# A change to a kernel

A Trainium2 kernel in raw Bass. Each change is traced through the code before it is run; then its result is given, and at the end why.

## The inputs

From the reference program:

~~~python
kernel_name = 'mk_prb_d1_jaxref_r8_0b5f7f'
~~~

The reference program's inputs, by name, type and shape:

~~~text
L0_attn_x: float32 [16, 256, 128]
L0_attn_Wqkv: float32 [128, 384]
L0_attn_bqkv: float32 [384]
L0_attn_Wout: float32 [128, 128]
L0_attn_bout: float32 [128]
L0_attn_omega: float32 [2, 16, 8, 32]
L0_attn_quad_nodes: float32 [2]
L0_attn_quad_weights: float32 [2]
L0_ffn_gamma_x: float32 [128]
L0_ffn_gamma_slot: float32 [128]
L0_ffn_slot_embeds: float32 [8, 64, 128]
L0_ffn_w1: float32 [128, 512]
L0_ffn_w2: float32 [512, 128]
~~~

## The kernel

This version passes the check below. Parts that the changes do not touch are left out, as marked.

~~~python
from contextlib import ExitStack
import concourse.bass as bass
from concourse import mybir
F32 = mybir.dt.float32
F32R = mybir.dt.float32r
F16 = mybir.dt.float16
BF16 = mybir.dt.bfloat16
ALU = mybir.AluOpType
ACT = mybir.ActivationFunctionType
AX_X = mybir.AxisListType.X
B, T, C = 16, 256, 128
HEADS, HD = 16, 8
R, M = 2, 32
PAIRS = HEADS // 2
GROUPS = 2
GP = PAIRS // GROUPS
TILES = T // 128
SLOTS = 512
NCH = SLOTS // 128
HID = 512
MCH = HID // 128
LN_EPS = 1e-5
NORM_FLOOR = 1e-24
DEN_FLOOR = 1e-6
CLIP = 20.0
LN_EXP = "natural_log_exp_and_others"
def count(b, per, extra):
    i, u = b
    if isinstance(i, int):
        return (2 * i + u) * per + extra
    return i * (2 * per) + (u * per + extra)
def landed(b, extra):
    i, u = b
    return i * 16 + 16 * extra
def after(eng, sem, value):
    if isinstance(value, int) and value <= 0:
        return
    eng.wait_ge(sem, value)
def hold(eng, sem, value):
    if isinstance(value, int) and value <= 0:
        return
    eng.wait_ge(sem, value)
    eng.nop(nofuse=True)
def step(b, k):
    i, u = b
    u += k
    return (i + u // 2, u % 2)
def run_rows(eng, row):
    for u in range(2):
        row((0, u), u == 0, True, True)
    with eng.Fori(1, B // 2 - 1) as i:
        for u in range(2):
            row((i, u), False, True, True)
    for u in range(2):
        row((B // 2 - 1, u), False, u == 0, False)
def build(nc, x, Wqkv, bqkv, Wout, bout, omega, nodes, weights, gamma_x, gamma_slot, slot_embeds,
          w1, w2, out):
    with ExitStack() as ctx:
        def sb(name, shape, dt=F32):
            return ctx.enter_context(nc.sbuf_tensor(name, shape, dt))
        def pb(name, shape):
            return ctx.enter_context(nc.psum_tensor(name, shape, F32))
        def sem(name):
            return ctx.enter_context(nc.semaphore(name))
        ident = sb("ident", [128, 128])
        ident16 = sb("ident16", [128, 128], F16)
        neg_ident = sb("neg_ident", [128, 128], BF16)
# ... lines 68 to 84 left out
        se_hi = sb("se_hi", [128, SLOTS], F32R)
        se_lo = sb("se_lo", [128, SLOTS], F32R)
        node_c = sb("node_c", [128, 1])
        weight_c = sb("weight_c", [128, 1])
        weight_pos = sb("weight_pos", [128, 1])
        node_b = sb("node_b", [32, R])
# ... lines 91 to 120 left out
        s_mask = sb("s_mask", [128, 2, 4, 128])
        sd_hi = sb("sd_hi", [128, 2, 4, 128], F32R)
        sd_lo = sb("sd_lo", [128, 2, 4, 128], F32R)
# ... lines 124 to 130 left out
        maxima = sb("maxima", [128, 6], BF16)
# ... lines 132 to 146 left out
        x01 = pb("x01", [128, 2, 512])
        x23 = pb("x23", [128, 2, 512])
# ... lines 149 to 152 left out
        d_feat = sem("d_feat")
# ... lines 154 to 178 left out
        se_t = sem("se_t")
        se_h = sem("se_h")
# ... lines 181 to 207 left out
        stk_ok = sem("stk_ok")
        ft_ok = sem("ft_ok")
        cl_ok = sem("cl_ok")
        fe_ok = sem("fe_ok")
        scd_ok = sem("scd_ok")
        sco_ok = sem("sco_ok")
        sm_ok = sem("sm_ok")
        sdh_ok = sem("sdh_ok")
        sdl_ok = sem("sdl_ok")
        soh_ok = sem("soh_ok")
        sol_ok = sem("sol_ok")
        cx_ok = sem("cx_ok")
        cs_ok = sem("cs_ok")
        nd_ok = sem("nd_ok")
        rd_ok = sem("rd_ok")
        at_ok = sem("at_ok")
        wo_ok = sem("wo_ok")
        lg_ok = sem("lg_ok")
        mx_ok = sem("mx_ok")
        sh_ok = sem("sh_ok")
        ed_ok = sem("ed_ok")
        ec_ok = sem("ec_ok")
        sl_ok = sem("sl_ok")
        slr_ok = sem("slr_ok")
        slv_ok = sem("slv_ok")
        slt_ok = sem("slt_ok")
        slh_ok = sem("slh_ok")
        sll_ok = sem("sll_ok")
        hd_ok = sem("hd_ok")
# ... lines 237 to 243 left out
        VE, VL, VY, VT, SS, SM, SL, SY, ST_, NQ, NM, NL, NY, NT, CS, CT_ = range(16)
        block = ctx.enter_context(nc.Block())
        @block.sync
        def _(sp):
            def load_x(b, off, w_xn, w_xr):
                after(sp, xn_ok, w_xn)
                after(sp, xr_ok, w_xr)
                sp.dma_start(xin[:, b[1], :, :],
                             x[bass.ds(off, T), :].rearrange("(j p) c -> p j c", p=128)).then_inc(d_x[b[1]], 16)
            def store(b, off, w_o2):
                after(sp, o2_ok, w_o2)
                sp.dma_start(out[bass.ds(off, T), :].rearrange("(j p) c -> p j c", p=128),
                             out_sb[:, b[1], :, :]).then_inc(d_out[b[1]], 16)
            def spread(dst, src, n):
                return sp.dma_start(dst[:, :], src.rearrange("(a n) -> a n", a=1).broadcast_to([dst.shape[0], n]))
            load_x((0, 0), 0, 0, 0)
            sp.dma_start(wqkv_f[:, :], Wqkv).then_inc(d_qkv, 16)
            sp.wait_ge(om_zero, 1)
            for hl in range(4):
                for r in range(R):
                    src = omega[r].rearrange("(g q) d m -> q d g m", q=4)[hl]
                    dst = omega_f[8 * hl:8 * hl + 8, :, :].rearrange("d (g u) f -> d g u f", u=2)[
                        :, :, hl // 2, 64 * (hl % 2) + 32 * r:64 * (hl % 2) + 32 * r + 32]
                    sp.dma_start(dst, src).then_inc(d_om, 16)
            load_x((0, 1), T, 0, 0)
            spread(gs_bc, gamma_slot, C).then_inc(d_se, 16)
            sp.dma_start(se_rows[:, :, :], slot_embeds.rearrange("(c p) d -> p c d", p=128)).then_inc(d_se, 16)
            sp.dma_start(w1_f[:, :], w1).then_inc(d_w1, 16)
            spread(bout_bc, bout, C).then_inc(d_bo, 16)
            sp.dma_start(w2_sb[:, :, :], w2.rearrange("(c p) d -> p c d", p=128)).then_inc(d_late, 16)
            wv = Wout.rearrange("(g q u d) n -> g u q d n", g=2, q=4, u=2)
            for g in range(GROUPS):
                for u in range(2):
                    a = 64 * g + 32 * u
                    sp.dma_start(wout_sb[a:a + 32, :], wv[g, u]).then_inc(d_late, 16)
            for u in range(2):
                load_x((1, u), (2 + u) * T, 1 + u, 1 + u)
# ... lines 281 to 292 left out
            for u in range(2):
                sp.wait_ge(d_out[u], 8 * B)
        LATE = 1 + 4
        @block.gpsimd
        def _(pool):
# ... lines 298 to 306 left out
            pool.tensor_copy(ident16[:, :], ident[:, :])
            pool.tensor_scalar(neg_ident[:, :], ident[:, :], -1.0, None, ALU.mult).then_inc(pool_id, 1)
            pool.memset(qf[:, :, :, :], 0.0)
            pool.memset(xg[:, :, :, C:C + 1], 1.0)
# ... lines 311 to 319 left out
            def residual(b):
                hold(pool, d_x[b[1]], landed(b, 1))
                hold(pool, o1_ok, count(b, 1, -1))
                pool.tensor_tensor(xres[:, b[1], :, :], xin[:, b[1], :, :],
                                   bout_bc[:, :].rearrange("p (a c) -> p a c", a=1).broadcast_to([128, TILES, C]),
                                   ALU.add).then_inc(xr_ok, 1)
            def squares(b):
                hold(pool, qkvs_ok, count(b, 1, 1))
                pool.tensor_tensor(qk_sq[:, :, :], qkv[:, :, 0:256], qkv[:, :, 0:256], ALU.mult).then_inc(sq_ok, 1)
            def placed(vz, b, j, q):
                a = 4 * b[1] + 2 * j
                return vz[:, a:a + 2, q, :].rearrange("p g (u c) -> p g u c", c=32)[:, :, 0:2, 8 * q:8 * q + 8]
            def v_of(j, q):
                return qkv[:, j, 256:384].rearrange("p (g q u d) -> p g q u d", g=2, q=4, u=2)[:, :, q]
            def place_v_high(b):
                hold(pool, qkvs_ok, count(b, 1, 1))
                hold(pool, cx_ok, count(b, 8, -8))
                for j in range(TILES):
                    for q in range(GP):
                        last = pool.tensor_copy(placed(vz_hi, b, j, q), v_of(j, q))
                last.then_inc(vzh_ok, 1)
            def place_v_low(b):
                hold(pool, vzh_ok, count(b, 1, 1))
                for j in range(TILES):
                    for q in range(GP):
                        last = pool.tensor_tensor(placed(vz_lo, b, j, q), v_of(j, q),
                                                  placed(vz_hi, b, j, q).bitcast(F32), ALU.subtract)
                last.then_inc(vz_ok, 1)
            def qk_apply(b):
                hold(pool, qk_nw, count(b, 3, 3))
                rn = small[:, NT, :].rearrange("p (j h a) -> p j h a", j=2, a=1).broadcast_to([128, 2, 32, HD])
                pool.tensor_tensor(qk_n[:, :, :].rearrange("p j (h d) -> p j h d", d=HD),
                                   qkv[:, :, 0:256].rearrange("p j (h d) -> p j h d", d=HD), rn,
                                   ALU.mult).then_inc(qkn_ok, 1)
            def stack_low(b):
                hold(pool, sthi_ok, count(b, 1, 1))
                hold(pool, qkn_ok, count(b, 1, 1))
                pool.tensor_tensor(stack[:, :, 1, :], qk_n[:, :, :].rearrange("p j (h d) -> p (j h) d", d=32),
                                   stack[:, :, 0, :], ALU.subtract).then_inc(stlo_ok, 1)
            def diag_low(b, p):
                hold(pool, sdh_ok, count(b, 8, p + 1))
                hold(pool, sm_ok, count(b, 8, p + 1))
                hold(pool, cx_ok, count(b, 8, p - 1))
                pool.tensor_tensor(sd_lo[:, p % 2, :, :], s_mask[:, p % 2, :, :],
                                   sd_hi[:, p % 2, :, :].bitcast(F32), ALU.subtract).then_inc(sdl_ok, 1)
            pool.wait_ge(d_bo, 16)
            residual((0, 0))
# ... lines 367 to 371 left out
            def row(b, first, nxt, nxt2):
                b1 = step(b, 1)
                for s in range(8):
                    if s == 2 and nxt:
                        squares(b1)
                    if s == 4 and nxt:
                        qk_apply(b1)
                    if s == 5 and nxt:
                        stack_low(b1)
                    diag_low(b, s)
                    if s == 2 and nxt:
                        residual(b1)
                        place_v_high(b1)
                    if s == 5 and nxt:
                        place_v_low(b1)
            run_rows(pool, row)
        @block.scalar
        def _(act):
            def ln_exp(src, log, y, w, done, got):
                nc.scalar.activation(small[:, log, 0:w], small[:, src, 0:w], ACT.Ln).then_inc(done, 1)
                after(act, done, got)
                nc.scalar.activation(small[:, y, 0:w], small[:, log, 0:w], ACT.Exp, scale=-0.5).then_inc(done, 1)
            def ln_root(b):
                after(act, ln_s, count(b, 3, 3))
                ln_exp(VE, VL, VY, 2, ln_a, count(b, 2, 1))
            def sum_squares(b):
                after(act, xn_ok, count(b, 1, 1))
                for j in range(TILES):
                    last = nc.scalar.activation(junk[:, j, :], xn[:, j, :], ACT.Square,
                                                accum_out=small[:, SS, j:j + 1])
                last.then_inc(ss_ok, 1)
            def rms_root(b):
                after(act, ss_cl, count(b, 1, 1))
                ln_exp(SM, SL, SY, 2, rms_a, count(b, 2, 1))
            def xt_high(b):
                after(act, tr_ok, count(b, 1, 1))
                nc.scalar.activation(xt_hi[:, b[1], :], x01[:, 0, :], ACT.Copy).then_inc(xth_ok, 1)
            def qk_root(b):
                after(act, red_ok, count(b, 2, 2))
                ln_exp(NM, NL, NY, 64, qk_a, count(b, 2, 1))
            def stack_high(b):
                after(act, qkn_ok, count(b, 1, 1))
                after(act, stt_ok, count(b, 2, 0))
                for q in (0, 2):
                    last = nc.scalar.activation(stack[:, :, q, :],
                                                qk_n[:, :, :].rearrange("p j (h d) -> p (j h) d", d=32), ACT.Copy)
                last.then_inc(sthi_ok, 1)
            def k_stack(b):
                after(act, stt_ok, count(b, 2, 2))
                nc.scalar.activation(stack_t[:, b[1], 1, :], x3h[0:96, :], ACT.Copy).then_inc(stk_ok, 1)
            def feature_exp(b, p):
                after(act, cl_ok, count(b, 8, p + 1))
                after(act, scd_ok, count(b, 8, p - 3))
                nc.scalar.activation(kf[:, p % 4, :], arg[:, p % 2, T:2 * T], ACT.Exp, bias=f_bias[:, 0:1])
                for h in range(2):
                    a = slice(64 * h, 64 * h + 64)
                    last = nc.scalar.activation(qf[a, p % 4, h, :], arg[a, p % 2, 0:T], ACT.Exp, bias=f_bias[a, 0:1])
                last.then_inc(fe_ok, 1)
            def off_high(b, p):
                after(act, sco_ok, count(b, 8, p + 1))
                after(act, cx_ok, count(b, 8, p - 1))
                nc.scalar.activation(so_hi[:, p % 2, :, :], p_off[:, 0:256], ACT.Copy).then_inc(soh_ok, 1)
            def diag_high(b, p):
                after(act, sm_ok, count(b, 8, p + 1))
                after(act, cx_ok, count(b, 8, p - 1))
                nc.scalar.activation(sd_hi[:, p % 2, :, :], s_mask[:, p % 2, :, :], ACT.Copy).then_inc(sdh_ok, 1)
            def ctx_copy(b, g):
                after(act, cx_ok, count(b, 8, 4 * g + 4))
                after(act, nd_ok, count(b, 2, g))
                nc.scalar.activation(ctx_sb[:, :], p_ctx[:, :, :, :], ACT.Copy).then_inc(cs_ok, 1)
            def dispatch_exp(b):
                after(act, sh_ok, count(b, 2, 1))
                nc.scalar.activation(disp[:, :, :], x01[:, :, :], ACT.Exp).then_inc(ed_ok, 1)
            def combine_exp(b):
                after(act, sh_ok, count(b, 2, 2))
                nc.scalar.activation(comb_t[:, :, :], x23[:, :, :], ACT.Exp).then_inc(ec_ok, 1)
            def slots_high(b):
                after(act, slt_ok, count(b, 1, 1))
                nc.scalar.activation(slot_hi[:, :], x01[:, 0, :], ACT.Copy).then_inc(slh_ok, 1)
            def gelu(b):
                for half, bank in enumerate((x01, x23)):
                    after(act, hd_ok, count(b, 2, half + 1))
                    nc.scalar.activation(hid_t[:, 2 * half:2 * half + 2, :], bank[:, :, :],
                                         ACT.Gelu).then_inc(ge_ok, 1)
                nc.scalar.preload_act_table_set(LN_EXP)
            def proc_copy(b):
                after(act, pr_ok, count(b, 1, 1))
                nc.scalar.activation(proc[:, :, 0:C], x23[:, 1, :], ACT.Copy).then_inc(prs_ok, 1)
            def spread(dst, src, n):
                return act.dma_start(dst[:, :], src.rearrange("(a n) -> a n", a=1).broadcast_to([dst.shape[0], n]))
            spread(gx_bc, gamma_x, C).then_inc(d_rows, 16)
            spread(bqkv_bc, bqkv, 3 * C).then_inc(d_rows, 16)
            spread(node_b, nodes, R).then_inc(d_feat, 16)
            for dst, src in ((node_c, nodes), (weight_c, weights)):
                for h in range(2):
                    act.dma_start(dst[64 * h:64 * h + 64, :],
                                  src.rearrange("(r m n) -> r m n", m=1, n=1).broadcast_to([R, M, 1])
                                  ).then_inc(d_feat, 16)
            b0, b1 = (0, 0), (0, 1)
            nc.scalar.preload_act_table_set(LN_EXP)
            ln_root(b0)
            sum_squares(b0)
            rms_root(b0)
            xt_high(b0)
            act.wait_ge(f_in, 1)
            nc.scalar.activation(om_scale[:, :], node_b2[:, :], ACT.Sqrt)
            nc.scalar.activation(coef[:, :], weight_pos[:, :], ACT.Sqrt).then_inc(f_root, 1)
# ... lines 479 to 483 left out
            act.wait_ge(d_se, 32)
            for c in range(NCH):
                last = nc.scalar.activation(junk[:, c, :], se_rows[:, c, :], ACT.Square,
                                            accum_out=small[:, CS, c:c + 1])
            last.then_inc(se_ss, 1)
            stack_high(b0)
            act.wait_ge(se_cl, 1)
            nc.scalar.activation(small[:, CT_, 4:8], small[:, CT_, 0:4], ACT.Ln).then_inc(se_a, 1)
            act.wait_ge(se_a, 1)
            nc.scalar.activation(small[:, CT_, 8:12], small[:, CT_, 4:8], ACT.Exp, scale=-0.5).then_inc(se_a, 1)
            sum_squares(b1)
            k_stack(b0)
            rms_root(b1)
            act.wait_ge(f_ok, 1)
            act.wait_ge(vz_const, 1)
            feature_exp(b0, 0)
            act.wait_ge(se_t, 1)
            nc.scalar.activation(se_hi[:, :], x01[:, 0, :], ACT.Copy).then_inc(se_h, 1)
            def row(b, first, nxt, nxt2):
                b1, b2, bp = step(b, 1), step(b, 2), step(b, -1)
                for s in range(8):
                    if s == 1 and nxt:
                        xt_high(b1)
                    if s == 1 and not first:
                        proc_copy(bp)
                    if s == 4:
                        dispatch_exp(b)
                    if s == 5:
                        ctx_copy(b, 0)
                    if s == 6:
                        slots_high(b)
                        if nxt:
                            k_stack(b1)
                    off_high(b, s)
                    if s < 7:
                        feature_exp(b, s + 1)
                    elif nxt:
                        feature_exp(b1, 0)
                    diag_high(b, s)
                    if s == 0 and not first:
                        ctx_copy(bp, 1)
                    if s == 1 and nxt2:
                        ln_root(b2)
                    if s == 2 and nxt:
                        qk_root(b1)
                    if s == 4:
                        combine_exp(b)
                        if nxt:
                            stack_high(b1)
                    if s == 5 and nxt2:
                        sum_squares(b2)
                    if s == 6 and nxt2:
                        rms_root(b2)
                    if s == 7:
                        gelu(b)
# ... lines 539 to 543 left out
        def _(dve):
            def newton(src, y, t, w, done, base, extra):
                ys, ts = small[:, y, 0:w], small[:, t, 0:w]
                nc.vector.scalar_tensor_tensor(ts, ys, -0.5, ys, ALU.mult, ALU.mult).then_inc(done, 1)
                after(dve, done, count(base, 3, extra - 2))
                nc.vector.tensor_tensor(ts, ts, small[:, src, 0:w], ALU.mult).then_inc(done, 1)
                after(dve, done, count(base, 3, extra - 1))
                nc.vector.scalar_tensor_tensor(ts, ts, 1.5, ys, ALU.add, ALU.mult).then_inc(done, 1)
                after(dve, done, count(base, 3, extra))
            def ln_stats(b):
                after(dve, d_x[b[1]], landed(b, 1))
                for j in range(TILES):
                    last = nc.vector.bn_stats(bn6[:, j, :], xin[:, b[1], j, :])
                last.then_inc(ln_s, 1)
                hold(dve, ln_s, count(b, 3, 1))
                for j in range(TILES):
                    last = nc.vector.bn_aggr(mv[:, j, :], bn6[:, j, :])
                last.then_inc(ln_s, 1)
                after(dve, ln_s, count(b, 3, 2))
                nc.vector.tensor_scalar(small[:, VE, 0:2], mv[:, :, 1], LN_EPS, None, ALU.add).then_inc(ln_s, 1)
            def ln_apply(b):
                after(dve, ln_a, count(b, 2, 2))
                after(dve, ln_s, count(b, 3, 3))
                newton(VE, VY, VT, 2, ln_n, b, 3)
                after(dve, tr_ok, count(b, 1, 0))
                for j in range(TILES):
                    last = nc.vector.tensor_scalar(xn[:, j, :], xin[:, b[1], j, :], mv[:, j, 0:1],
                                                   small[:, VT, j:j + 1], ALU.subtract, ALU.mult)
                last.then_inc(xn_ok, 1)
            def ss_floor(b):
                after(dve, ss_ok, count(b, 1, 1))
                nc.vector.tensor_scalar(small[:, SM, 0:2], small[:, SS, 0:2], NORM_FLOOR, None,
                                        ALU.max).then_inc(ss_cl, 1)
            def rms_apply(b):
                after(dve, rms_a, count(b, 2, 2))
                after(dve, ss_cl, count(b, 1, 1))
                newton(SM, SY, ST_, 2, rms_n, b, 3)
                after(dve, sl_ok, count(b, 1, -1))
                for j in range(TILES):
                    last = nc.vector.scalar_tensor_tensor(xg[:, b[1], j, 0:C], xn[:, j, :], small[:, ST_, j:j + 1],
                                                          gx_rt[:, :], ALU.mult, ALU.mult)
                last.then_inc(xg_ok, 1)
            def xt_low(b):
                after(dve, xth_ok, count(b, 1, 1))
                nc.vector.tensor_tensor(xt_lo[:, b[1], :], x01[:, 0, :], xt_hi[:, b[1], :].bitcast(F32),
                                        ALU.subtract).then_inc(xtl_ok, 1)
            def qkv_bias(b):
                after(dve, vz_ok, count(b, 1, 0))
                after(dve, qkn_ok, count(b, 1, 0))
                for j in range(TILES):
                    after(dve, qkv_ok, count(b, 2, j + 1))
                    last = nc.vector.tensor_tensor(qkv[:, j, :], x01[:, j, 0:384], bqkv_bc[:, :], ALU.add)
                last.then_inc(qkvs_ok, 1)
            def qk_norms(b):
                after(dve, sq_ok, count(b, 1, 1))
                nc.vector.tensor_reduce(small[:, NQ, :], qk_sq[:, :, :].rearrange("p j (h d) -> p (j h) d", d=HD),
                                        AX_X, ALU.add).then_inc(red_ok, 1)
                after(dve, red_ok, count(b, 2, 1))
                nc.vector.tensor_scalar(small[:, NM, :], small[:, NQ, :], NORM_FLOOR, None,
                                        ALU.max).then_inc(red_ok, 1)
            def qk_newton(b):
                after(dve, qk_a, count(b, 2, 2))
                after(dve, red_ok, count(b, 2, 2))
                newton(NM, NY, NT, 64, qk_nw, b, 3)
            def q_stack(b):
                after(dve, stt_ok, count(b, 2, 1))
                nc.vector.tensor_copy(stack_t[:, b[1], 0, :], x2h[0:96, :]).then_inc(stq_ok, 1)
            def clip_arg(b, p):
                after(dve, ft_ok, count(b, 8, p + 1))
                after(dve, fe_ok, count(b, 8, p - 1))
                nc.vector.tensor_scalar(arg[:, p % 2, :], p_feat[:, :], f_low[:, 0:1], f_high[:, 0:1], ALU.max,
                                        ALU.min).then_inc(cl_ok, 1)
            def mask(b, p):
                after(dve, scd_ok, count(b, 8, p + 1))
                after(dve, sdl_ok, count(b, 8, p - 1))
                nc.vector.tensor_tensor(s_mask[:, p % 2, :, :], p_diag[:, :, :],
                                        causal[:, :].rearrange("p (a t) -> p a t", a=1).broadcast_to([128, 4, 128]),
                                        ALU.mult).then_inc(sm_ok, 1)
            def off_low(b, p):
                after(dve, soh_ok, count(b, 8, p + 1))
                after(dve, cx_ok, count(b, 8, p - 1))
                nc.vector.tensor_tensor(so_lo[:, p % 2, :, :], p_off[:, 0:256],
                                        so_hi[:, p % 2, :, :].bitcast(F32), ALU.subtract).then_inc(sol_ok, 1)
            def ctx_gather(b, g):
                after(dve, cs_ok, count(b, 2, g + 1))
                for u in range(2):
                    a, h = 64 * g + 32 * u, slice(T * u, T * u + T)
                    nc.vector.tensor_copy(num[a:a + 32, :], ctx_sb[32 * u:32 * u + 32, h])
                    last = nc.vector.tensor_scalar(den[a:a + 32, :], ctx_sb[64 + 32 * u:96 + 32 * u, h], DEN_FLOOR,
                                                   None, ALU.max)
                last.then_inc(nd_ok, 1)
            def ctx_norm(b):
                after(dve, nd_ok, count(b, 2, 2))
                nc.vector.reciprocal(rden[:, :], den[:, :]).then_inc(rd_ok, 1)
                after(dve, rd_ok, count(b, 1, 1))
                after(dve, wo_ok, count(b, 1, 0))
                nc.vector.tensor_tensor(attn_t[:, :], num[:, :], rden[:, :], ALU.mult).then_inc(at_ok, 1)
            def token_maxima(b):
                after(dve, lg_ok, count(b, 2, 1))
                nc.vector.tensor_reduce(maxima[:, 4:6], x01[:, :, :], AX_X, ALU.max)
            def slot_maxima(b):
                after(dve, lg_ok, count(b, 2, 2))
                nc.vector.tensor_reduce(maxima[:, 0:4], x23[:, :, :].rearrange("p a (c t) -> p (a c) t", t=T),
                                        AX_X, ALU.max).then_inc(mx_ok, 1)
            def slots_norm(b):
                after(dve, sl_ok, count(b, 1, 1))
                v = x01[:, :, 0:258].rearrange("p a (c d) -> p a c d", d=129)
                nc.vector.reciprocal(slot_rs[:, :, :], v[:, :, :, C]).then_inc(slr_ok, 1)
                after(dve, slr_ok, count(b, 1, 1))
                rs = slot_rs[:, :, :].rearrange("p a (c d) -> p a c d", d=1).broadcast_to([128, 2, 2, C])
                nc.vector.tensor_tensor(slot_v[:, :, :].rearrange("p (a c) d -> p a c d", a=2), v[:, :, :, 0:C], rs,
                                        ALU.mult).then_inc(slv_ok, 1)
            def slots_low(b):
                after(dve, slh_ok, count(b, 1, 1))
                nc.vector.tensor_tensor(slot_lo[:, :], x01[:, 0, :], slot_hi[:, :].bitcast(F32),
                                        ALU.subtract).then_inc(sll_ok, 1)
            def add_experts(b):
                after(dve, fi_ok, count(b, 1, 1))
# ... lines 662 to 669 left out
            def add_attention(b):
                after(dve, wo_ok, count(b, 1, 1))
                after(dve, o1_ok, count(b, 1, 1))
                after(dve, d_out[b[1]], landed(b, 0))
                nc.vector.tensor_tensor(out_sb[:, b[1], :, :],
                                        x23[:, 1, 0:256].rearrange("p (j c) -> p j c", j=2), ffn_res[:, :, :],
                                        ALU.add).then_inc(o2_ok, 1)
# ... lines 677 to 687 left out
            nc.vector.tensor_tensor(wqkv_lo[:, :], wqkv_f[:, :], wqkv_hi[:, :].bitcast(F32),
                                    ALU.subtract).then_inc(wq_split, 1)
            xt_low(b0)
            dve.wait_ge(d_feat, 16 * 5)
            nc.vector.tensor_scalar(node_b2[:, :], node_b[:, :], 0.0, 2.0, ALU.max, ALU.mult)
            nc.vector.tensor_scalar(weight_pos[:, :], weight_c[:, :], 0.0, 1.0 / M, ALU.max, ALU.mult).then_inc(f_in, 1)
            nc.vector.tensor_scalar(f_low[:, :], node_c[:, :], -CLIP, None, ALU.add)
            nc.vector.tensor_scalar(f_high[:, :], node_c[:, :], CLIP, None, ALU.add)
            qkv_bias(b0)
            dve.wait_ge(f_root, 1)
            nc.vector.tensor_scalar(coef_pos[:, :], coef[:, :], 1e-30, None, ALU.max).then_inc(f_pos, 1)
            dve.wait_ge(d_om, 16 * 8)
            for r in range(R):
# ... lines 701 to 710 left out
            nc.vector.tensor_tensor(omega_st[64:96, :, :], omega_f[:, :, :], omega_st[0:32, :, :],
                                    ALU.subtract).then_inc(om_s, 1)
            dve.wait_ge(f_ln, 1)
            nc.vector.tensor_tensor(f_bias[:, :], coef_ln[:, :], node_c[:, :], ALU.subtract).then_inc(f_ok, 1)
            dve.wait_ge(d_se, 32)
            nc.vector.tensor_scalar(gs_rt[:, :], gs_bc[:, :], float(C) ** 0.5, None, ALU.mult).then_inc(gs_s, 1)
            dve.wait_ge(se_ss, 1)
            nc.vector.tensor_scalar(small[:, CT_, 0:4], small[:, CS, 0:4], NORM_FLOOR, None, ALU.max).then_inc(se_cl, 1)
            ln_apply(b1)
            dve.wait_ge(se_a, 2)
# ... lines 721 to 726 left out
            dve.wait_ge(se_nw, 3)
            dve.wait_ge(gs_s, 1)
            for c in range(NCH):
                last = nc.vector.scalar_tensor_tensor(se_n[:, c, :], se_rows[:, c, :], small[:, CT_, 12 + c:13 + c],
                                                      gs_rt[:, :], ALU.mult, ALU.mult)
            last.then_inc(se_ok, 1)
            q_stack(b0)
            ss_floor(b1)
            clip_arg(b0, 0)
            rms_apply(b1)
            dve.wait_ge(se_h, 1)
            nc.vector.tensor_tensor(se_lo[:, :], x01[:, 0, :], se_hi[:, :].bitcast(F32), ALU.subtract).then_inc(se_l, 1)
            dve.wait_ge(d_w1, 16)
            nc.vector.tensor_copy(w1_hi[:, :], w1_f[:, :]).then_inc(w1_split, 1)
            dve.wait_ge(w1_split, 1)
            nc.vector.tensor_tensor(w1_lo[:, :], w1_f[:, :], w1_hi[:, :].bitcast(F32), ALU.subtract).then_inc(w1_split, 1)
            def row(b, first, nxt, nxt2):
                b1, b2, bp = step(b, 1), step(b, 2), step(b, -1)
                for s in range(8):
                    if s == 1:
                        if not first:
                            ctx_gather(bp, 1)
                        if nxt:
                            xt_low(b1)
                    if s == 2:
                        if nxt:
                            qkv_bias(b1)
                        if not first:
                            add_experts(bp)
                            add_attention(bp)
                    if s == 5:
                        slots_norm(b)
                    if s == 6:
                        slots_low(b)
                        if nxt:
                            q_stack(b1)
                    if s == 3:
                        token_maxima(b)
                    if s < 7:
                        clip_arg(b, s + 1)
                    elif nxt:
                        clip_arg(b1, 0)
                    if s == 3:
                        slot_maxima(b)
                    off_low(b, s)
                    mask(b, s)
                    if s == 0 and nxt2:
                        ln_stats(b2)
                    if s == 1 and not first:
                        ctx_norm(bp)
                    if s == 2 and nxt:
                        qk_norms(b1)
                    if s == 3 and nxt:
                        qk_newton(b1)
                    if s == 4 and nxt2:
                        ln_apply(b2)
                    if s == 5:
                        ctx_gather(b, 0)
                        if nxt2:
                            ss_floor(b2)
                    if s == 7 and nxt2:
                        rms_apply(b2)
            run_rows(dve, row)
            last_row = (B // 2 - 1, 1)
            ctx_gather(last_row, 1)
            ctx_norm(last_row)
            add_experts(last_row)
            add_attention(last_row)
        @block.tensor
        def _(pe):
            def three(dst, a_hi, a_lo, w_hi, w_lo, start, stop):
                for i, (a, w) in enumerate(((a_hi, w_hi), (a_hi, w_lo), (a_lo, w_hi))):
                    mm = nc.tensor.matmul(dst, a, w, start=start and i == 0, stop=stop and i == 2,
                                          skip_group_check=True)
                return mm
            def transposes(b):
                after(pe, xg_ok, count(b, 1, 1))
# ... lines 804 to 807 left out
                for j in range(TILES):
                    mm = nc.tensor.transpose(x01[:, 0, 256 + 128 * j:384 + 128 * j], xg[:, b[1], j, 0:C],
                                             ident[:, :])
                mm.then_inc(tr_ok, 1)
            def qkv_product(b):
                after(pe, xtl_ok, count(b, 1, 1))
                after(pe, xth_ok, count(b, 1, 1))
                for j in range(TILES):
                    sl = slice(128 * j, 128 * j + 128)
                    three(x01[:, j, 0:384], xt_hi[:, b[1], sl], xt_lo[:, b[1], sl], wqkv_hi[:, :], wqkv_lo[:, :],
                          True, True).then_inc(qkv_ok, 1)
            def stacks(b):
                after(pe, stlo_ok, count(b, 1, 1))
                after(pe, sthi_ok, count(b, 1, 1))
                after(pe, ec_ok, count(b, 1, 0))
                for k, bank in enumerate((x2h, x3h)):
                    for g in range(4):
                        for j in range(TILES):
                            mm = nc.tensor.transpose(bank[0:96, 256 * g + 128 * j:256 * g + 128 * j + 128],
                                                     stack[:, 8 * j + 4 * k + g, :, :].rearrange("p a d -> p (a d)"),
                                                     ident16[:, :])
                    mm.then_inc(stt_ok, 1)
            def project(b, p):
                after(pe, stq_ok, count(b, 1, 1))
                after(pe, stk_ok, count(b, 1, 1))
                after(pe, cl_ok, count(b, 8, p))
                g = p // 2
                for k in range(2):
                    mm = nc.tensor.matmul(p_feat[:, T * k:T * k + T], omega_st[:, p, :],
                                          stack_t[:, b[1], k, T * g:T * g + T], start=True, stop=True)
                mm.then_inc(ft_ok, 1)
            def scores(b, p):
                after(pe, fe_ok, count(b, 8, p + 1))
                after(pe, sm_ok, count(b, 8, p))
                after(pe, soh_ok, count(b, 8, p))
                after(pe, sol_ok, count(b, 8, p))
                q, k = qf[:, p % 4, :, :], kf[:, p % 4, :]
                nc.tensor.matmul(p_off[:, 0:256], k[:, 0:128], q[:, :, 128:256], start=True,
                                 stop=True).then_inc(sco_ok, 1)
                nc.tensor.matmul(p_diag[:, 0:2, :], k[:, 0:128], q[:, :, 0:128], start=True, stop=True)
                nc.tensor.matmul(p_diag[:, 2:4, :], k[:, 128:256], q[:, :, 128:256], start=True,
                                 stop=True).then_inc(scd_ok, 1)
            def context(b, p):
                g, q = p // GP, p % GP
                after(pe, sdh_ok, count(b, 8, p + 1))
                after(pe, sdl_ok, count(b, 8, p + 1))
                after(pe, soh_ok, count(b, 8, p + 1))
                after(pe, sol_ok, count(b, 8, p + 1))
                after(pe, vzh_ok, count(b, 1, 1))
                after(pe, vz_ok, count(b, 1, 1))
                if q == 0:
                    after(pe, cs_ok, count(b, 2, g))
                t0, t1 = 4 * b[1] + g, 4 * b[1] + 2 + g
                lo, hi = p_ctx[:, :, 0, :], p_ctx[:, :, 1, :]
                x = p % 2
                three(lo, vz_hi[:, t0, q, :], vz_lo[:, t0, q, :], sd_hi[:, x, 0:2, :], sd_lo[:, x, 0:2, :], q == 0, False)
                three(hi, vz_hi[:, t0, q, :], vz_lo[:, t0, q, :], so_hi[:, x, :, :], so_lo[:, x, :, :], False, False)
                three(hi, vz_hi[:, t1, q, :], vz_lo[:, t1, q, :], sd_hi[:, x, 2:4, :], sd_lo[:, x, 2:4, :], False,
                    q == GP - 1).then_inc(cx_ok, 1)
            def attention_out(b):
                after(pe, at_ok, count(b, 1, 1))
                after(pe, prs_ok, count(b, 1, 1))
                for j in range(TILES):
                    mm = nc.tensor.matmul(x23[:, 1, 128 * j:128 * j + 128], attn_t[:, 128 * j:128 * j + 128],
                                          wout_sb[:, :], start=True, stop=True)
                mm.then_inc(wo_ok, 1)
            def logits(b, nxt):
                if nxt:
                    after(pe, qkvs_ok, count(b, 1, 2))
                after(pe, ge_ok, count(b, 2, 0))
                after(pe, o1_ok, count(b, 1, 0))
                after(pe, o2_ok, count(b, 1, 0))
                hi, lo = xt_hi[:, b[1], 256:512], xt_lo[:, b[1], 256:512]
                for j in range(TILES):
                    sl = slice(128 * j, 128 * j + 128)
                    mm = three(x01[:, j, :], hi[:, sl], lo[:, sl], se_hi[:, :], se_lo[:, :], True, False)
                mm.then_inc(lg_ok, 1)
                for c in range(NCH):
                    sl = slice(128 * c, 128 * c + 128)
                    mm = three(x23[:, c // 2, T * (c % 2):T * (c % 2) + T], se_hi[:, sl], se_lo[:, sl], hi, lo,
                               c % 2 == 0, False)
                mm.then_inc(lg_ok, 1)
            def shift(b):
                after(pe, mx_ok, count(b, 1, 1))
                for c in range(NCH):
                    for j in range(TILES):
                        mm = nc.tensor.matmul(x01[:, j, 128 * c:128 * c + 128],
                                              maxima[:, c:c + 1].broadcast_to([128, 128]), neg_ident[:, :],
                                              start=False, stop=True, skip_group_check=True)
                mm.then_inc(sh_ok, 1)
                ni = neg_ident[:, :].rearrange("p (a t) -> p a t", a=1).broadcast_to([128, 2, 128])
                for j in range(TILES):
                    for h in range(2):
                        v = x23[:, h, :].rearrange("p (c t) -> p c t", c=2)[:, :, 128 * j:128 * j + 128]
                        mm = nc.tensor.matmul(v, maxima[:, 4 + j:5 + j].broadcast_to([128, 128]), ni,
                                              start=False, stop=True, skip_group_check=True)
                mm.then_inc(sh_ok, 1)
            def slot_sums(b):
                after(pe, ed_ok, count(b, 1, 1))
                for c in range(NCH):
                    for j in range(TILES):
                        mm = nc.tensor.matmul(x01[:, c // 2, 129 * (c % 2):129 * (c % 2) + 129],
                                              disp[:, j, 128 * c:128 * c + 128], xg[:, b[1], j, :],
                                              start=(j == 0), stop=(j == TILES - 1), skip_group_check=True)
                mm.then_inc(sl_ok, 1)
            def slots_transposed(b):
                after(pe, slv_ok, count(b, 1, 1))
                for c in range(NCH):
                    mm = nc.tensor.transpose(x01[:, 0, 128 * c:128 * c + 128], slot_v[:, c, :], ident[:, :])
                mm.then_inc(slt_ok, 1)
            def hidden(b, nxt):
                after(pe, sll_ok, count(b, 1, 1))
# ... lines 920 to 925 left out
                for m in range(MCH):
# ... lines 927 to 929 left out
                    if m % 2:
                        mm.then_inc(hd_ok, 1)
            def processed(b):
                after(pe, ge_ok, count(b, 2, 2))
                for m in range(MCH):
                    for c in range(NCH):
                        mm = nc.tensor.matmul(x23[:, 1, 128 * c:128 * c + 128], hid_t[:, m, 128 * c:128 * c + 128],
                                              w2_sb[:, m, :], start=(m == 0 and c == 0), stop=(m == MCH - 1),
                                              skip_group_check=True)
                mm.then_inc(pr_ok, 1)
            def combine(b):
                after(pe, prs_ok, count(b, 1, 1))
                after(pe, ec_ok, count(b, 1, 1))
                for j in range(TILES):
                    for c in range(NCH):
                        mm = nc.tensor.matmul(x23[:, 0, 129 * j:129 * j + 129], comb_t[:, c, 128 * j:128 * j + 128],
                                              proc[:, c, :], start=(c == 0), stop=(c == NCH - 1),
                                              skip_group_check=True)
                mm.then_inc(fi_ok, 1)
            b0 = (0, 0)
            pe.wait_ge(pool_id, 5)
# ... lines 951 to 958 left out
            for c in range(NCH):
                mm = nc.tensor.transpose(x01[:, 0, 128 * c:128 * c + 128], se_n[:, c, :], ident[:, :])
            mm.then_inc(se_t, 1)
            project(b0, 1)
            pe.wait_ge(vz_const, 2)
            pe.wait_ge(se_l, 1)
            def row(b, first, nxt, nxt2):
                b1, bp = step(b, 1), step(b, -1)
                for s in range(8):
                    scores(b, s)
                    if s > 0:
                        context(b, s - 1)
                    elif not first:
                        context(bp, 7)
                    if s == 0:
                        if nxt:
                            transposes(b1)
                        if not first:
                            processed(bp)
                    if s == 1:
                        if nxt:
                            qkv_product(b1)
                        if not first:
                            combine(bp)
                            attention_out(bp)
                    if s == 2:
                        if first:
                            pe.wait_ge(w1_split, 2)
                            pe.wait_ge(d_late, 16 * LATE)
                        logits(b, nxt)
                    if s == 3:
                        shift(b)
                    if s == 4:
                        slot_sums(b)
                    if s == 5:
                        if nxt:
                            stacks(b1)
                        slots_transposed(b)
                    if s == 6:
                        hidden(b, nxt)
                    if s < 6:
                        project(b, s + 2)
                    elif nxt:
                        project(b1, s - 6)
            run_rows(pe, row)
            last_row = (B // 2 - 1, 1)
            context(last_row, 7)
            processed(last_row)
            combine(last_row)
            attention_out(last_row)
_INS = ['L0_attn_x', 'L0_attn_Wqkv', 'L0_attn_bqkv', 'L0_attn_Wout', 'L0_attn_bout', 'L0_attn_omega',
        'L0_attn_quad_nodes', 'L0_attn_quad_weights', 'L0_ffn_gamma_x', 'L0_ffn_gamma_slot',
        'L0_ffn_slot_embeds', 'L0_ffn_w1', 'L0_ffn_w2']
def kernel(**inputs):
# ... lines 1013 to 1015 left out
    from concourse.bass_utils import run_bass_kernel_spmd as _run
    nc = _bacc.Bacc("TRN2", target_bir_lowering=False, num_devices=1)
    shapes = {'L0_attn_x': (B * T, C), 'L0_ffn_slot_embeds': (SLOTS, C)}
    arrays, args = {}, []
    for name in _INS:
# ... lines 1021 to 1024 left out
        args.append(nc.dram_tensor(f"in_{name}_dram", a.shape, _mybir.dt.from_np(a.dtype), kind="ExternalInput").ap())
    args.append(nc.dram_tensor("out_0_dram", (B * T, C), _mybir.dt.float32, kind="ExternalOutput").ap())
# ... lines 1027 to 1030 left out
~~~

## The check

Each version is built for the chip and then run in the instruction-level simulator with its race detector on. The run must end, and the outputs must be finite and agree with the reference within bounds. A version can fail by a data race, a semaphore race, a deadlock, NaN or inf, wrong values, a read of memory that it has not written, or a refusal by the build. The simulator fills memory that was never written with NaN and refuses most reads of bytes that still belong to an earlier tile.

## Change 1, to the kernel above

~~~diff
--- before.py
+++ after.py
@@ -214,6 +214,7 @@
         sm_ok = sem("sm_ok")
         sdh_ok = sem("sdh_ok")
         sdl_ok = sem("sdl_ok")
+        sdl7_ok = sem("sdl7_ok")
         soh_ok = sem("soh_ok")
         sol_ok = sem("sol_ok")
         cx_ok = sem("cx_ok")
@@ -224,7 +225,8 @@
         wo_ok = sem("wo_ok")
         lg_ok = sem("lg_ok")
         mx_ok = sem("mx_ok")
-        sh_ok = sem("sh_ok")
+        shd_ok = sem("shd_ok")
+        shc_ok = sem("shc_ok")
         ed_ok = sem("ed_ok")
         ec_ok = sem("ec_ok")
         sl_ok = sem("sl_ok")
@@ -258,6 +260,12 @@
                 return sp.dma_start(dst[:, :], src.rearrange("(a n) -> a n", a=1).broadcast_to([dst.shape[0], n]))
             load_x((0, 0), 0, 0, 0)
             sp.dma_start(wqkv_f[:, :], Wqkv).then_inc(d_qkv, 16)
+            spread(node_b, nodes, R).then_inc(d_feat, 16)
+            for dst, src in ((node_c, nodes), (weight_c, weights)):
+                for h in range(2):
+                    sp.dma_start(dst[64 * h:64 * h + 64, :],
+                                  src.rearrange("(r m n) -> r m n", m=1, n=1).broadcast_to([R, M, 1])
+                                  ).then_inc(d_feat, 16)
             sp.wait_ge(om_zero, 1)
             for hl in range(4):
                 for r in range(R):
@@ -378,7 +386,8 @@
                         qk_apply(b1)
                     if s == 5 and nxt:
                         stack_low(b1)
-                    diag_low(b, s)
+                    if s < 7:
+                        diag_low(b, s)
                     if s == 2 and nxt:
                         residual(b1)
                         place_v_high(b1)
@@ -440,10 +449,10 @@
                 after(act, nd_ok, count(b, 2, g))
                 nc.scalar.activation(ctx_sb[:, :], p_ctx[:, :, :, :], ACT.Copy).then_inc(cs_ok, 1)
             def dispatch_exp(b):
-                after(act, sh_ok, count(b, 2, 1))
+                after(act, shd_ok, count(b, 1, 1))
                 nc.scalar.activation(disp[:, :, :], x01[:, :, :], ACT.Exp).then_inc(ed_ok, 1)
             def combine_exp(b):
-                after(act, sh_ok, count(b, 2, 2))
+                after(act, shc_ok, count(b, 1, 1))
                 nc.scalar.activation(comb_t[:, :, :], x23[:, :, :], ACT.Exp).then_inc(ec_ok, 1)
             def slots_high(b):
                 after(act, slt_ok, count(b, 1, 1))
@@ -461,12 +470,6 @@
                 return act.dma_start(dst[:, :], src.rearrange("(a n) -> a n", a=1).broadcast_to([dst.shape[0], n]))
             spread(gx_bc, gamma_x, C).then_inc(d_rows, 16)
             spread(bqkv_bc, bqkv, 3 * C).then_inc(d_rows, 16)
-            spread(node_b, nodes, R).then_inc(d_feat, 16)
-            for dst, src in ((node_c, nodes), (weight_c, weights)):
-                for h in range(2):
-                    act.dma_start(dst[64 * h:64 * h + 64, :],
-                                  src.rearrange("(r m n) -> r m n", m=1, n=1).broadcast_to([R, M, 1])
-                                  ).then_inc(d_feat, 16)
             b0, b1 = (0, 0), (0, 1)
             nc.scalar.preload_act_table_set(LN_EXP)
             ln_root(b0)
@@ -494,11 +497,11 @@
             sum_squares(b1)
             k_stack(b0)
             rms_root(b1)
+            act.wait_ge(se_t, 1)
+            nc.scalar.activation(se_hi[:, :], x01[:, 0, :], ACT.Copy).then_inc(se_h, 1)
             act.wait_ge(f_ok, 1)
             act.wait_ge(vz_const, 1)
             feature_exp(b0, 0)
-            act.wait_ge(se_t, 1)
-            nc.scalar.activation(se_hi[:, :], x01[:, 0, :], ACT.Copy).then_inc(se_h, 1)
             def row(b, first, nxt, nxt2):
                 b1, b2, bp = step(b, 1), step(b, 2), step(b, -1)
                 for s in range(8):
@@ -615,10 +618,19 @@
                                         ALU.min).then_inc(cl_ok, 1)
             def mask(b, p):
                 after(dve, scd_ok, count(b, 8, p + 1))
-                after(dve, sdl_ok, count(b, 8, p - 1))
+                if p == 1:
+                    after(dve, sdl7_ok, count(b, 1, 0))
+                else:
+                    after(dve, sdl_ok, count(b, 7, p - 1))
                 nc.vector.tensor_tensor(s_mask[:, p % 2, :, :], p_diag[:, :, :],
                                         causal[:, :].rearrange("p (a t) -> p a t", a=1).broadcast_to([128, 4, 128]),
                                         ALU.mult).then_inc(sm_ok, 1)
+            def last_diag_low(b):
+                after(dve, sdh_ok, count(b, 8, 8))
+                after(dve, sm_ok, count(b, 8, 8))
+                after(dve, cx_ok, count(b, 8, 6))
+                nc.vector.tensor_tensor(sd_lo[:, 1, :, :], s_mask[:, 1, :, :], sd_hi[:, 1, :, :].bitcast(F32),
+                                        ALU.subtract).then_inc(sdl7_ok, 1)
             def off_low(b, p):
                 after(dve, soh_ok, count(b, 8, p + 1))
                 after(dve, cx_ok, count(b, 8, p - 1))
@@ -640,7 +652,7 @@
                 nc.vector.tensor_tensor(attn_t[:, :], num[:, :], rden[:, :], ALU.mult).then_inc(at_ok, 1)
             def token_maxima(b):
                 after(dve, lg_ok, count(b, 2, 1))
-                nc.vector.tensor_reduce(maxima[:, 4:6], x01[:, :, :], AX_X, ALU.max)
+                nc.vector.tensor_reduce(maxima[:, 4:6], x01[:, :, :], AX_X, ALU.max).then_inc(mx_ok, 1)
             def slot_maxima(b):
                 after(dve, lg_ok, count(b, 2, 2))
                 nc.vector.tensor_reduce(maxima[:, 0:4], x23[:, :, :].rearrange("p a (c t) -> p (a c) t", t=T),
@@ -733,9 +745,9 @@
             q_stack(b0)
             ss_floor(b1)
             clip_arg(b0, 0)
-            rms_apply(b1)
             dve.wait_ge(se_h, 1)
             nc.vector.tensor_tensor(se_lo[:, :], x01[:, 0, :], se_hi[:, :].bitcast(F32), ALU.subtract).then_inc(se_l, 1)
+            rms_apply(b1)
             dve.wait_ge(d_w1, 16)
             nc.vector.tensor_copy(w1_hi[:, :], w1_f[:, :]).then_inc(w1_split, 1)
             dve.wait_ge(w1_split, 1)
@@ -766,14 +778,14 @@
                         clip_arg(b, s + 1)
                     elif nxt:
                         clip_arg(b1, 0)
+                    if s == 1 and not first:
+                        ctx_norm(bp)
+                    off_low(b, s)
+                    mask(b, s)
                     if s == 3:
                         slot_maxima(b)
-                    off_low(b, s)
-                    mask(b, s)
                     if s == 0 and nxt2:
                         ln_stats(b2)
-                    if s == 1 and not first:
-                        ctx_norm(bp)
                     if s == 2 and nxt:
                         qk_norms(b1)
                     if s == 3 and nxt:
@@ -784,8 +796,10 @@
                         ctx_gather(b, 0)
                         if nxt2:
                             ss_floor(b2)
-                    if s == 7 and nxt2:
-                        rms_apply(b2)
+                    if s == 7:
+                        last_diag_low(b)
+                        if nxt2:
+                            rms_apply(b2)
             run_rows(dve, row)
             last_row = (B // 2 - 1, 1)
             ctx_gather(last_row, 1)
@@ -850,7 +864,10 @@
             def context(b, p):
                 g, q = p // GP, p % GP
                 after(pe, sdh_ok, count(b, 8, p + 1))
-                after(pe, sdl_ok, count(b, 8, p + 1))
+                if p < 7:
+                    after(pe, sdl_ok, count(b, 7, p + 1))
+                else:
+                    after(pe, sdl7_ok, count(b, 1, 1))
                 after(pe, soh_ok, count(b, 8, p + 1))
                 after(pe, sol_ok, count(b, 8, p + 1))
                 after(pe, vzh_ok, count(b, 1, 1))
@@ -887,21 +904,23 @@
                     mm = three(x23[:, c // 2, T * (c % 2):T * (c % 2) + T], se_hi[:, sl], se_lo[:, sl], hi, lo,
                                c % 2 == 0, False)
                 mm.then_inc(lg_ok, 1)
-            def shift(b):
-                after(pe, mx_ok, count(b, 1, 1))
+            def shift_combine(b):
+                after(pe, mx_ok, count(b, 2, 1))
+                ni = neg_ident[:, :].rearrange("p (a t) -> p a t", a=1).broadcast_to([128, 2, 128])
+                for j in range(TILES):
+                    for h in range(2):
+                        v = x23[:, h, :].rearrange("p (c t) -> p c t", c=2)[:, :, 128 * j:128 * j + 128]
+                        mm = nc.tensor.matmul(v, maxima[:, 4 + j:5 + j].broadcast_to([128, 128]), ni,
+                                              start=False, stop=True, skip_group_check=True)
+                mm.then_inc(shc_ok, 1)
+            def shift_dispatch(b):
+                after(pe, mx_ok, count(b, 2, 2))
                 for c in range(NCH):
                     for j in range(TILES):
                         mm = nc.tensor.matmul(x01[:, j, 128 * c:128 * c + 128],
                                               maxima[:, c:c + 1].broadcast_to([128, 128]), neg_ident[:, :],
                                               start=False, stop=True, skip_group_check=True)
-                mm.then_inc(sh_ok, 1)
-                ni = neg_ident[:, :].rearrange("p (a t) -> p a t", a=1).broadcast_to([128, 2, 128])
-                for j in range(TILES):
-                    for h in range(2):
-                        v = x23[:, h, :].rearrange("p (c t) -> p c t", c=2)[:, :, 128 * j:128 * j + 128]
-                        mm = nc.tensor.matmul(v, maxima[:, 4 + j:5 + j].broadcast_to([128, 128]), ni,
-                                              start=False, stop=True, skip_group_check=True)
-                mm.then_inc(sh_ok, 1)
+                mm.then_inc(shd_ok, 1)
             def slot_sums(b):
                 after(pe, ed_ok, count(b, 1, 1))
                 for c in range(NCH):
@@ -986,8 +1005,6 @@
                             pe.wait_ge(w1_split, 2)
                             pe.wait_ge(d_late, 16 * LATE)
                         logits(b, nxt)
-                    if s == 3:
-                        shift(b)
                     if s == 4:
                         slot_sums(b)
                     if s == 5:
@@ -1000,6 +1017,9 @@
                         project(b, s + 2)
                     elif nxt:
                         project(b1, s - 6)
+                    if s == 3:
+                        shift_combine(b)
+                        shift_dispatch(b)
             run_rows(pe, row)
             last_row = (B // 2 - 1, 1)
             context(last_row, 7)
~~~

### Trace

1. The hunks, in order.
- Semaphores: `sdl7_ok` is new, and `sh_ok` becomes `shd_ok` and `shc_ok`.
- Sync: the five `d_feat` loads (`node_b`, `node_c`, `weight_c`) move here from the scalar queue.
- Pool: `diag_low` runs only for s < 7.
- Scalar: `dispatch_exp` waits on `shd_ok` and `combine_exp` on `shc_ok`. The `d_feat` loads go. The `se_hi` copy moves ahead of `feature_exp(b0, 0)`.
- Vector: `mask` gets new wait counts. `last_diag_low` is new (`s_mask`, `sd_hi`, `sd_lo` slot 1). `token_maxima` increments `mx_ok`. `rms_apply(b1)` moves behind `se_lo`. `ctx_norm` moves ahead of `off_low`, and `slot_maxima` moves behind `mask`.
- PE: `context` waits on `sdl_ok` at 7 per row, or on `sdl7_ok` for p = 7. `shift` becomes `shift_combine` (x23) and `shift_dispatch` (x01), both after `project`.

2. The `d_feat` loads. Five DMAs each add 16, and `dve.wait_ge(d_feat, 16 * 5)` needs all 80. They stand before `sp.wait_ge(om_zero, 1)`, so they depend on no compute. The destinations and sources are unchanged, and only the full count releases the reader. That wait closes the move.

3. Does `mask` still wait for the old reader of its slot? Take row number n (2i + u).
- p = 2 waits `sdl_ok` for 7n + 1, which is `diag_low` of p = 0. That is right, and p = 7 waits for 7n + 6, which is p = 5.
- p = 1 waits `sdl7_ok` for n, which is the last `last_diag_low` of the preceding row. That is right.
- p = 0 waits for 7n − 1. The previous reader of slot 0 is p = 6 of row n − 1, the 7n-th increment, so the count is one short.

Can `mask` then overwrite `s_mask[:, 0]` under Pool's read? `mask(b, 0)` also waits `scd_ok` for 8n + 1, from `scores(b, 0)`. PE issues those matmuls after `context(bp, 6)`, whose wait is `after(pe, sdl_ok, count(b, 7, p + 1))`, that is 7n. PE cannot reach the scores before Pool's seventh increment, so the order exists transitively.

4. The slot of `sd_lo`. `last_diag_low` writes `sd_lo[:, 1]`. Its previous reader is `context(b, 5)`, and `after(dve, cx_ok, count(b, 8, 6))` covers it. The next writer is Pool's `diag_low` at p = 1 of the following row, which waits `cx_ok` for 8(n + 1), so `context(b, 7)` is finished, and that context itself waited for `sdl7_ok`. `sd_hi` and `s_mask` come through `sdh_ok` and `sm_ok` at 8. All operands are SBUF and on the same partitions.

5. Could `last_diag_low` deadlock the vector queue? It needs `sdh_ok` 8n + 8. Scalar's `diag_high(b, 7)` stands after `feature_exp(b1, 0)`, which needs `clip_arg(b1, 0)`, and this comes earlier on the vector queue at s = 7. It also needs `mask(b, 7)`, again earlier. `gelu` stands after `diag_high`. The sixth context is issued by PE at s = 6. In the final row `nxt` is false and the same waits hold. No cycle appears.

6. The startup reorder. Scalar now waits for `se_t` before `feature_exp(b0, 0)`. `se_t` comes from PE after `se_ok`, which the vector engine reaches before `q_stack(b0)`. Lines just before PE's `se_t` transposes are left out; what is visible feeding them (`k_stack(b0)`) is already issued on scalar. `rms_apply(b1)` waits only on `rms_a` and its own counters, and scalar has issued `rms_root(b1)` by then. `ctx_norm(bp)` still follows `ctx_gather(bp, 1)`, which supplies `nd_ok`. No circular wait is seen.

7. The maxima and the shifts. In the earlier code one `mx_ok` increment, on `slot_maxima`, released both shifts. The vector order at s = 3 is now `token_maxima`, `clip_arg(b, 4)`, `off_low(b, 3)`, `mask(b, 3)`, `slot_maxima`. `token_maxima` raises `mx_ok` to 2n + 1 and `slot_maxima` raises it to 2n + 2.
`shift_dispatch` waits for 2n + 2. It writes x01, whose reader `token_maxima` is done by then, and it takes columns 0 to 3 of `maxima`. Those are ready.
`shift_combine` waits `after(pe, mx_ok, count(b, 2, 1))`, that is 2n + 1. It reads `maxima` columns 4 and 5, which are ready. It writes x23 with `start=False`.

8. Who else touches x23 at that moment? `slot_maxima` does: `nc.vector.tensor_reduce(maxima[:, 0:4], x23[:, :, :]...)`. Its own wait is `lg_ok` 2n + 2, so it begins after the logits. Does anything make `shift_combine` wait until that read is over? The waits PE passes beforehand in row 0 are these:
- `scores(b, 3)`: `fe_ok` 4, `sm_ok` 3, `soh_ok` 3, `sol_ok` 3.
- `context(b, 2)`: `sdh_ok` 3, `sdl_ok` 3, `soh_ok` 3, `sol_ok` 3.
- `project(b, 5)`: `cl_ok` 5, from `clip_arg(b, 4)`.
- `shift_combine`: `mx_ok` 1.

Each is met by a vector instruction before `slot_maxima`; the latest is `clip_arg(b, 4)`. `off_low(b, 3)` and `mask(b, 3)` still stand between it and the reduction. The only increment `slot_maxima` makes is the second `mx_ok`, and `shift_combine` does not wait for it.

9. Does the other direction order them, with the reduction first waiting for the shift? `slot_maxima` waits only for `lg_ok`, and `mask(b, 3)` for `scd_ok` 4 from the scores, ahead of the shift. `off_low(b, 3)` depends on scalar's `off_high`. Nothing refers to `shc_ok`. So the PE writes and the vector read of x23 are unordered both ways, on the same bytes and banks. The Trainium skill's PSUM page says a TensorE write and a VectorE read on one bank and quadrant at the same time collide, and that the hardware does not arbitrate. In timing the shift is released early, while the reduction waits behind two elementwise operations, so overlap is likely. The same holds for n = 1, n = 7 and n = 15.

10. The rest of the split. `combine_exp` waits `shc_ok` n + 1 and reads x23 after the shift. `dispatch_exp` waits `shd_ok` n + 1. Each has a single incrementing instruction per row, and `mx_ok` is raised by one engine in order. No semaphore fault shows there.

11. Weighing. The `mask` count at p = 0 is short but covered through PE, and the move of the last `diag_low` is covered by `sdl7_ok` and `cx_ok`. The fault is `shift_combine` writing x23 on the first `mx_ok` increment while `slot_maxima` still has to read it. It is present from the first row on every schedule, as two unordered accesses to PSUM. Values altered by that overlap would come later than the detector's report. The forecast is a data race in x23.

Verdict before the run: it fails with a data race (chance of passing: 4 in 100).

### Result

The version failed with a data race.

~~~text
PsumBankConflict: PSUM bank conflict (core 0): DVE READ(x23) and the earlier PE WRITE(x23) both use PSUM bank 6, partitions 0-31, and nothing orders them: the earlier instruction is PE instruction #112 and engine DVE is only synchronized with PE instructions through #98.
Prior Instruction I-3006 :  PE Matmult out=[dt.float32@x23_set+128:[[1024, 128], [256, 2], [1, 128]]] in=[dt.bfloat16@neg_ident_set:[[128, 128], [0, 2], [1, 128]], dt.bfloat16@maxima_set+5:[[6, 128], [0, 128]]] start_tensor_calc=False stop_tensor_calc=True tile_size=(128, 128) tile_position=(0, 0) 
Current Instruction I-1832 : DVE TensorReduce wait:S[lg_ok]>=2 out=[dt.bfloat16@maxima_set:[[6, 128], [1, 4]]] in=[dt.float32@x23_set:[[1024, 128], [256, 4], [1, 256]]] op=AluOpType.max axis=AxisListType.X  update:S[mx_ok]++1
~~~

## Trying a fix

Steps 8 and 9 found this fault: the PE write of I-3006 is `shift_combine`, the DVE read of I-1832 is `slot_maxima`, both on x23's bank 6. `shift_combine` must wait for the row's second `mx_ok` increment, raised when that reduction completes.

~~~diff
--- before.py
+++ after.py
@@ -906,5 +906,5 @@
                 mm.then_inc(lg_ok, 1)
             def shift_combine(b):
-                after(pe, mx_ok, count(b, 2, 1))
+                after(pe, mx_ok, count(b, 2, 2))
                 ni = neg_ident[:, :].rearrange("p (a t) -> p a t", a=1).broadcast_to([128, 2, 128])
                 for j in range(TILES):
~~~

Each row raises `mx_ok` twice, so 2n + 2 follows the whole read of x23 before the first shift writes it. The reduction needs only the logits and earlier vector work, whose inputs PE issues before the shifts, so no cycle appears. The next row's increments follow its logits, after this wait. A second fault from the startup reorder or `last_diag_low` could still show, but their printed waits seem sound. Chance of passing: 90 in 100.

The patched version passed the check.

The run bears out the cause: with `shift_combine` held until the second `mx_ok` increment the report is gone, and no second fault showed; the patched version was not run on a chip. The patch cures the fault and adds no more order than the read of x23 needs. It gives up the early start of `shift_combine`; the split into two shifts and their order stay. The first `mx_ok` increment now releases nothing by itself, and the wait in `shift_dispatch` repeats a count already met.

## Why change 1 failed

The deciding rule, from the message and the PSUM page: accesses by two engines to one bank and quadrant need an order. In the original kernel `mx_ok` rose once per row, on `slot_maxima`, ahead of both shifts.

A chip would be exposed too (not run): the PSUM page says an overlapping TensorE write and VectorE read raise `PSUM_COLLISION` and mostly return wrong data. If the read merely came later, the maxima would be taken from already shifted logits.

The trace in hindsight. The forecast of a data race in x23 was right. Steps 8 and 9 decided it.

False in step 8: "Each is met by a vector instruction before `slot_maxima`". `fe_ok`, `soh_ok` and `sdh_ok` are raised on scalar and `sdl_ok` on Pool; of the counts listed, only `sm_ok`, `sol_ok`, `cl_ok` and `mx_ok` are raised by the vector engine. Its list also omits `vzh_ok`, `vz_ok`, `stq_ok` and `stk_ok`, each 1 in row 0. None of them orders the read. Step 9's "Nothing refers to `shc_ok`" holds for the vector engine but not for scalar: scalar's `combine_exp` waits on it, at s = 4, and no vector instruction up to `slot_maxima` depends on that.

Step 6 rests on left-out PE lines: the PE wait for `se_ok` is not printed, nor are the lines that `k_stack(b0)` is said to feed. The patched version keeps that startup order and the `mask` count 7n − 1, so the simulator accepts both. The trace named no second fault.

To carry over. When a shared release is split so that part of the work starts on an earlier increment, list every reader that still needs the old contents of the buffer that this part overwrites and, in PSUM, every other engine's access to the same bank and quadrant. Check that each one has finished at that increment or is ordered with this part by another wait, not only that the operands are ready.
